# A change to a kernel

A Trainium2 kernel in raw Bass. Each change is traced through the code before it is run; then its result is given, and at the end why.

## The inputs

The reference program's inputs, by name, type and shape:

~~~text
x: float32 [8, 128, 128]
ctx_768: float32 [8, 128, 96]
mask_BxS_bf1: bool [8, 128]
mask_BxS2_bf1: bool [8, 128]
mask_BxS2_bk0: bool [8, 128]
L0_attn_Wq: float32 [128, 1024]
L0_attn_Wk: float32 [128, 1024]
L0_attn_Wv: float32 [128, 1024]
L0_attn_Wo: float32 [1024, 128]
L0_xattn_Wq: float32 [128, 512]
L0_xattn_Wk: float32 [96, 512]
L0_xattn_Wv: float32 [96, 512]
L0_xattn_Wout: float32 [512, 128]
L0_xattn_bout: float32 [128]
L0_ffn_router_w: float32 [8, 128]
L0_ffn_w1: float32 [8, 128, 512]
L0_ffn_b1: float32 [8, 512]
L0_ffn_w2: float32 [8, 512, 128]
L0_ffn_b2: float32 [8, 128]
L1_attn_Wq: float32 [16, 128, 64]
L1_attn_Wk: float32 [16, 128, 64]
L1_attn_Wv: float32 [16, 128, 64]
L1_attn_proj_w: float32 [128, 1024]
L1_attn_proj_b: float32 [128]
L1_xattn_Wq: float32 [128, 128]
L1_xattn_Wk: float32 [96, 128]
L1_xattn_Wv: float32 [96, 128]
L1_xattn_W_film_in: float32 [128, 256]
L1_xattn_b_film_in: float32 [256]
L1_xattn_W_film_out: float32 [128, 256]
L1_xattn_b_film_out: float32 [256]
L1_xattn_g_norm_in: float32 [128]
L1_xattn_b_norm_in: float32 [128]
L1_xattn_g_norm_out: float32 [128]
L1_xattn_b_norm_out: float32 [128]
L1_xattn_g_ffn: float32 [128]
L1_xattn_b_ffn: float32 [128]
L1_xattn_W1: float32 [128, 512]
L1_xattn_b1: float32 [512]
L1_xattn_W2: float32 [512, 128]
L1_xattn_b2: float32 [128]
L1_xattn_log_dt: float32 [128]
L1_xattn_A_re: float32 [128, 64]
L1_xattn_A_im: float32 [128, 64]
L1_xattn_C_re: float32 [128, 64]
L1_xattn_C_im: float32 [128, 64]
L1_xattn_D_skip: float32 [128]
L1_xattn_mod_gate: float32 []
L1_ffn_wqkv: float32 [2, 128, 1536]
L1_ffn_q_scale: float32 [2, 64]
L1_ffn_k_scale: float32 [2, 64]
L1_ffn_wo: float32 [2, 512, 128]
L1_ffn_ln_g: float32 [2, 128]
L1_ffn_ln_b: float32 [2, 128]
L1_ffn_w1: float32 [2, 128, 682]
L1_ffn_b1: float32 [2, 682]
L1_ffn_w2: float32 [2, 341, 128]
L1_ffn_b2: float32 [2, 128]
L2_attn_Wq: float32 [128, 128]
L2_attn_bq: float32 [128]
L2_attn_Wk: float32 [128, 128]
L2_attn_bk: float32 [128]
L2_attn_Wv: float32 [128, 128]
L2_attn_bv: float32 [128]
L2_attn_Wo: float32 [128, 128]
L2_attn_bo: float32 [128]
L2_attn_rel_k_emb: float32 [257, 8]
L2_attn_rel_v_emb: float32 [257, 8]
L2_xattn_Wq: float32 [128, 128]
L2_xattn_Wk: float32 [96, 128]
L2_xattn_Wv: float32 [96, 128]
L2_xattn_Wo: float32 [128, 128]
L2_ffn_gate_w: float32 [128, 8]
L2_ffn_w1: float32 [8, 128, 512]
L2_ffn_w2: float32 [8, 512, 128]
L3_attn_Wq_down: float32 [128, 1024]
L3_attn_Wk_down: float32 [128, 1024]
L3_attn_Wv_down: float32 [128, 1024]
L3_attn_Wq_up_c: float32 [64, 4]
L3_attn_Wq_up_e: float32 [64, 4]
L3_attn_Wk_up_c: float32 [64, 4]
L3_attn_Wk_up_e: float32 [64, 4]
L3_attn_Wv_up: float32 [64, 8]
L3_attn_Wc: float32 [128, 128]
L3_xattn_ln_x_g: float32 [96]
L3_xattn_ln_x_b: float32 [96]
L3_xattn_ln_l_g: float32 [128]
L3_xattn_ln_l_b: float32 [128]
L3_xattn_qn_g: float32 [64]
L3_xattn_kn_g: float32 [64]
L3_xattn_Wq: float32 [128, 128]
L3_xattn_Wkv: float32 [256, 96]
L3_xattn_Wlkv: float32 [256, 128]
L3_xattn_Wo: float32 [128, 128]
L3_xattn_bo: float32 [128]
L3_ffn_w_g: float32 [128, 8]
L3_ffn_c_fc: float32 [8, 128, 512]
L3_ffn_c_proj: float32 [8, 512, 128]
~~~

## The kernel

This version passes the check below. Parts that the changes do not touch are left out, as marked.

~~~python
import itertools
from contextlib import ExitStack
import numpy as np
import concourse.bass as bass
from concourse import mybir
LAYERS = (0, 1, 2, 3, 4, 5, 6, 7, 8, 9, 10, 11)
ALU = mybir.AluOpType
ACT = mybir.ActivationFunctionType
F32 = mybir.dt.float32
BF16 = mybir.dt.bfloat16
AX_X = mybir.AxisListType.X
ds = bass.ds
P = 128
B = 8
PAIRS = B // 2
D = 128
CTX = 96
BANK = 512
# ... lines 19 to 21 left out
    def __init__(self, sem, names, base=0):
        self.sem, self.names, self.now, self.base = sem, list(names), 0, base
        self.last_turn, self.left_out = None, []
        assert len(set(self.names)) == len(self.names)
    def leave_out(self, turn, names):
        self.last_turn, self.left_out = turn, [n for n in names if n in self.names]
# ... lines 28 to 42 left out
    def at(self, name, it=0):
        place = self.names.index(name)
        if isinstance(it, int) and it == self.last_turn:
            place -= sum(n in self.left_out for n in self.names[:place])
        return (it + 1) * len(self.names) + (self.base + place + 1)
class Core:
    def __init__(self, nc, ctx):
        self.nc, self.ctx, self.counts = nc, ctx, {}
# ... lines 51 to 61 left out
        self.counts[name].base = self.counts[name].raised
# ... lines 63 to 87 left out
        self.tensor, self.at = tensor, 0
    def take(self, *shape):
        n = int(np.prod(shape))
        ap = self.tensor[:, self.at:self.at + n]
        self.at += n
        assert self.at <= self.tensor.shape[1], self.at
        if len(shape) == 2:
            ap = ap.rearrange("p (a b) -> p a b", a=shape[0])
        if len(shape) == 3:
            ap = ap.rearrange("p (a b c) -> p a b c", a=shape[0], b=shape[1])
        return ap
def for_heads(bias, n=4):
    return bias.unsqueeze(1).broadcast_to([bias.shape[0], n, bias.shape[1]])
def layer_l0_xattn(core, tag, w):
    nc, ps, norm = core.nc, core.ps, NormInBlock(core)
    H, K = 8, 64
    CH = H * K // P
# ... lines 105 to 110 left out
    shift, prob = c.take(2, BANK), c.take(H, P)
# ... lines 112 to 114 left out
    rows = lambda n: slice(K * n, K * n + K)
    half = lambda h: slice(h * BANK, h * BANK + BANK)
    (ones_set, x_out, biased, filled, emptied, scores, tops, shifted, turned, exped, valued, inverse, normed, added) = (
        core.count(n) for n in (
            "ones_set", "x_out", "x_biased", "bank_filled", "bank_emptied", "attn_scores", "attn_tops", "attn_shifted",
            "attn_turned", "attn_exped", "attn_valued", "attn_inverse", "attn_normed", "attn_added"))
# ... lines 121 to 295 left out
        self.sem, self.raised, self.base = sem, 0, 0
    def up(self, by=1):
        self.raised += by
        return by
    def at(self, n, by=1):
        return self.base + (n + 1) * by
class NormInBlock:
    EVENTS = ("stats", "aggr", "eps", "rstd", "xn", "turned")
    def __init__(self, core, src=None, out=None, earlier=None):
        self.core, self.nc = core, core.nc
        self.src, self.out = core.x if src is None else src, core.xn if out is None else out
        self.halves = 0 if earlier is None else earlier.halves + 2
        counts = [core.count(f"norm_{n}") for n in self.EVENTS] if earlier is None else earlier.counts
        self.counts = counts
# ... lines 310 to 315 left out
        nc, core, half = self.nc, self.core, B // 2
# ... lines 317 to 326 left out
        core, half = self.core, B // 2
# ... lines 328 to 338 left out
        core, half = self.core, B // 2
        pool.wait_ge(self.eps.sem, self.half(self.eps, h))
        rows = slice(half * h, half * h + half)
# ... lines 342 to 349 left out
class SmallHeads:
    STEPS = 2 * B
    EVENTS = ("scores", "tops", "shifted", "turned", "exped", "valued", "outs", "back", "inverse", "normed",
              "turned_out", "outT", "projected", "added")
    def __init__(self, core, c, wo, more=None, o=None):
        self.core, self.nc, self.wo = core, core.nc, wo
# ... lines 356 to 360 left out
        self.shift, self.top = c.take(4, BANK), c.take(4, 4)
# ... lines 362 to 503 left out
def layer_l2_xattn(core, tag, w):
    nc, ps, norm = core.nc, core.ps, NormInBlock(core)
# ... lines 506 to 509 left out
    ones_set, keys_made, values_made, keys_out, keys_read, keys_out1, values_out, x_out, queries_made, queries_out = (
        core.count(n) for n in ("ones_set", "keys_made", "values_made", "keys_out", "keys_read",
                                                "keys_out1", "values_out", "x_out", "queries_made", "queries_out"))
# ... lines 513 to 583 left out
def layer_l3_attn(core, tag, w):
    nc, ps, norm = core.nc, core.ps, NormInBlock(core)
# ... lines 586 to 593 left out
    (ones_set, eff_made, eff_out, x_out, made, rotated, k_summed, q_summed, keys_out, values_made, values_out) = (
        core.count(n) for n in ("ones_set", "eff_made", "eff_out", "x_out", "made", "rotated",
                                                "k_summed", "q_summed", "keys_out", "values_made", "values_out"))
    half = lambda h: slice(h * BANK, h * BANK + BANK)
    ORDER = (("k", eff_k[:, 0, :]), ("ks", eff_k[:, 1, :]), ("q", eff_q[:, 0, :]), ("qs", eff_q[:, 1, :]))
    with nc.Block(tag, no_gpsimd_drain=True) as block:
# ... lines 600 to 651 left out
        def _(act):
# ... lines 653 to 668 left out
            for h in range(2):
                act.wait_ge(k_summed.sem, k_summed.at(h))
                for i in range(4):
                    nc.scalar.activation(sm.km[:, i, half(h)], keys[:, half(h)], ACT.Identity,
                                         scale=of_four[:, i:i + 1]).then_inc(keys_out.sem, keys_out.up())
# ... lines 674 to 690 left out
class Link:
    def __init__(self, eng, chain):
        self.eng, self.chain, self.n = eng, chain, 0
    def __call__(self, *instructions):
        for ins in instructions:
            ins.then_inc(self.chain.sem, self.chain.up())
            self.n += 1
        self.eng.wait_ge(self.chain.sem, self.chain.at(self.n - 1))
# ... lines 699 to 703 left out
        self.core, self.nc, self.tag = core, core.nc, tag
# ... lines 705 to 707 left out
        self.picks, self.before = [c.take(B, 8) for _ in range(2)], [c.take(B, 8) for _ in range(2)]
        self.chain, self.scored, self.shifted, self.exped, self.picked, self.counted, self.done = (
            core.count(f"route_{n}") for n in ("chain", "logits", "shifted", "exp", "picks", "counts", "by_token"))
    def scores(self, n=0):
        at = 64 * n
# ... lines 713 to 745 left out
class RouteToPlaces(Route):
    CAP = int(2 * 1.25 * B * P // 8)
    CAP += CAP % 2
    FIRST, LAST = 2, 6
    ROWS = (LAST - FIRST) * CAP
# ... lines 751 to 762 left out
        self.left, self.kept = [c.take(B, 16) for _ in range(2)], [c.take(B, 8) for _ in range(2)]
# ... lines 764 to 770 left out
    def pe_counts(self, pe, k):
        nc, ones, counts = self.nc, self.core.ones[:, :], self.scores(k)
# ... lines 773 to 791 left out
    def dve_place(self, dve, link, k):
        nc, some, mine = self.nc, slice(self.FIRST, self.LAST), self.of(k)
        counts, kept, spots = self.by_batch(self.scores(k)), self.kept[k], self.spots[:, self.of(k), :]
# ... lines 795 to 802 left out
    def dve(self, dve):
        nc, val, prob, kept = self.nc, self.val, self.prob, self.kept
# ... lines 805 to 832 left out
def mixture(core, tag, c, w1, w2, act_func, route, aside=None):
    nc, ps, x, norm = core.nc, core.ps, core.x, NormInBlock(core)
# ... lines 835 to 863 left out
            def up(u):
                e, h = u // 2, u % 2
                if h == 0:
                    pe.wait_ge(loads[e % 2].sem, loads[e % 2].at(e // 2, 32))
                for i in range(HC):
                    if u > 0:
                        pe.wait_ge(up_out.sem, up_out.at((u - 1) * HC + i))
                    nc.tensor.matmul(ps[UP_BANKS[i]][:, :], wa[e % 2][:, i * P:(i + 1) * P], core.xnT[:, half(h)],
                                     start=True, stop=True).then_inc(up_made.sem, up_made.up())
# ... lines 873 to 964 left out
def layer_l3_ffn(core, tag, w, w1, w2):
    nc, ps, x, norm = core.nc, core.ps, core.x, NormInBlock(core)
# ... lines 967 to 969 left out
    CAP, FIRST, LAST, ROWS = route.CAP, route.FIRST, route.LAST, route.ROWS
# ... lines 971 to 1040 left out
            def up(j):
                e, h = jobs[j]
                pe.wait_ge(load_of(e).sem, load_of(e).at(0, 32) if e < 2 else load_of(e).at(0, 64))
                tokens = takenT[:, (e - FIRST) * CAP:(e - FIRST) * CAP + CAP] if h is None else core.xnT[:, half(h)]
                for i in range(HC):
                    if j > 0:
                        pe.wait_ge(up_out.sem, up_out.at((j - 1) * HC + i))
                    nc.tensor.matmul(ps[UP_BANKS[i]][:, 0:N(j)], wa[:, e, i * P:(i + 1) * P], tokens,
                                     start=True, stop=True).then_inc(up_made.sem, up_made.up())
# ... lines 1050 to 1176 left out
def layer_l0_ffn(core, tag, w, w1, w2):
    nc, ps, norm = core.nc, core.ps, NormInBlock(core)
    E, HC = 8, 4
    CAP = int(P * 2.0 / E) + 1
    N = B * CAP
    PARTS = ((0, 3), (3, 6), (6, 8))
# ... lines 1183 to 1191 left out
    own, left, top = c.take(P)[0:64, :], c.take(P)[0:64, :], c.take(8)[0:64, :]
# ... lines 1193 to 1196 left out
     weighed, gathered, copied, up, gelu, down, down_out, filled, emptied, spread, added) = (
        core.count(n) for n in (
            "route_chain", "route_logits", "route_shifted", "route_exp", "route_by_token", "route_by_expert",
            "route_chosen", "route_gates", "route_picks", "route_counts", "x_out", "rows_loaded", "attn_tops",
            "attn_shifted", "attn_scores", "qk_out", "attn_projected", "attn_exped", "attn_valued", "attn_outs",
            "bank_filled", "bank_emptied", "attn_turned", "attn_added"))
    turns = [("given", k, h) for k in range(3) for h in range(2)] + [("out", k, h) for k in range(3) for h in range(2)]
    at = {1: {0: turns[0], 1: turns[1]}, 2: {0: turns[2], 1: turns[3]}, 3: {0: turns[4], 1: turns[5]},
          5: {0: turns[6], 1: turns[7]}, 7: {0: turns[8], 1: turns[9]}, 9: {0: turns[10], 1: turns[11]}}
    spread_at = {6: 0, 8: 1, 10: 2}
    with nc.Block(tag, no_gpsimd_drain=True) as block:
# ... lines 1208 to 1222 left out
        def _(pe):
# ... lines 1224 to 1248 left out
            def turn(task):
# ... lines 1250 to 1253 left out
                first, last = PARTS[k]
# ... lines 1255 to 1369 left out
def layer_l0_attn(core, tag, w):
    nc, ps, norm = core.nc, core.ps, NormInBlock(core)
    CH, K = 8, 64
# ... lines 1373 to 1376 left out
    top, tot, inv = c.take(2, CH), c.take(2, CH), c.take(2, CH)
# ... lines 1378 to 1383 left out
        core.count(n) for n in (
            "x_out", "keys_out1", "keys_out", "keys_made", "attn_tops", "attn_exped", "attn_turned", "qk_out",
            "exped_left", "queries_made", "queries_out", "attn_shifted", "attn_scores", "attn_inverse", "attn_normed",
            "attn_valued", "attn_outs", "attn_projected", "attn_added"))
    with nc.Block(tag, no_gpsimd_drain=True) as block:
# ... lines 1389 to 1494 left out
        def _(dve):
# ... lines 1496 to 1506 left out
            for s in range(B + 2):
                if s < B:
# ... lines 1509 to 1512 left out
                    nc.vector.reciprocal(inv[:, s % 2, :], tot[:, s % 2, :]).then_inc(inverse.sem, inverse.up())
# ... lines 1514 to 1532 left out
def layer_l1_attn(core, tag, w):
    nc, ps, norm = core.nc, core.ps, NormInBlock(core)
    H, K, UNITS, STEPS = 16, 64, B // 2, 2 * B
# ... lines 1536 to 1542 left out
    shift, prob = c.take(2, BANK), c.take(8, P)
# ... lines 1544 to 1548 left out
    rows = lambda n: slice(K * n, K * n + K)
# ... lines 1550 to 1552 left out
        core.count(n) for n in (
            "ones_set", "x_out", "bank_filled", "bank_emptied", "v_stored", "v_loaded0", "v_loaded1",
            "attn_scores", "attn_tops", "attn_shifted", "attn_turned", "attn_exped", "attn_valued", "attn_inverse",
            "attn_normed", "attn_added"))
# ... lines 1557 to 1569 left out
    with nc.Block(tag, no_gpsimd_drain=True) as block:
# ... lines 1571 to 1596 left out
        def _(pe):
# ... lines 1598 to 1603 left out
            def project(u, m):
# ... lines 1605 to 1609 left out
                else:
                    weight, first = (wq, 4 * (m - 4)) if m < 8 else (wk, 4 * (m - 8))
# ... lines 1612 to 1621 left out
            for n in TURNS:
                if 0 <= n < STEPS:
                    for i in range(2):
                        pe.wait_ge(shifted.sem, shifted.at(2 * n + i))
                        if n > 0:
                            pe.wait_ge(exped.sem, exped.at(2 * (n - 1) + i))
# ... lines 1628 to 1659 left out
                if 0 <= n < STEPS:
# ... lines 1661 to 1665 left out
                    for i in range(2):
                        if n > 0:
                            pe.wait_ge(normed.sem, normed.at(2 * (n - 1) + i))
                        pe.wait_ge(exped.sem, exped.at(2 * n + i))
# ... lines 1670 to 1686 left out
        def _(act):
# ... lines 1688 to 1692 left out
            def empty(u, m):
# ... lines 1694 to 1699 left out
                else:
                    dst, first, scale = (qT, 4 * (m - 4), K ** -0.5) if m < 8 else (kT, 4 * (m - 8), 1.0)
# ... lines 1702 to 1709 left out
            for n in TURNS:
                if 0 <= n < STEPS:
                    for i in range(2):
                        act.wait_ge(turned.sem, turned.at(2 * n + i))
                        nc.scalar.activation(prob[:, 4 * i:4 * i + 4, :], by_head(ps[T_BANKS[i]][:, :]), ACT.Exp) \
                            .then_inc(exped.sem, exped.up())
# ... lines 1716 to 1732 left out
        def _(dve):
# ... lines 1734 to 1737 left out
            for n in range(-1, STEPS):
# ... lines 1739 to 1748 left out
                if n >= 0:
                    for i in range(2):
                        dve.wait_ge(valued.sem, valued.at(2 * n + i))
                        out = ps[O_BANKS[i]][:, 0:4 * (K + 1)].rearrange("p (h k) -> p h k", k=K + 1)
                        nc.vector.reciprocal(inv[:, i, :], out[:, :, K]).then_inc(inverse.sem, inverse.up())
# ... lines 1754 to 1763 left out
        super().__init__(core, out=out)
        self.first, self.chained = core.count("norm_first"), core.count("chained")
    def pool(self, pool, h):
        core, tt, rows = self.core, self.nc.gpsimd.tensor_tensor, slice(B // 2 * h, B // 2 * (h + 1))
# ... lines 1768 to 1777 left out
def layer_l3_xattn(core, tag, w):
    nc, ps = core.nc, core.ps
    H, K, STEPS = 2, 64, B // 2
# ... lines 1781 to 1789 left out
    shift, prob = c.take(2, BANK), c.take(8, P).rearrange("p (h n) t -> p h n t", h=2)
# ... lines 1791 to 1797 left out
    rows = lambda h: slice(K * h, K * h + K)
# ... lines 1799 to 1805 left out
        core.count(n) for n in (
            "ones_set", "qk_turned", "keys_out1", "keys_made", "values_made", "values_out", "squared", "reduced",
            "summed", "rooted", "united", "turned_half", "keys_out", "x_out", "x_biased", "qk_made", "made_squared",
            "made_reduced", "made_clamped", "made_rooted", "added_half", "keys_read", "queries_out", "queries_made",
            "qk_out", "attn_scores", "attn_tops", "attn_shifted", "attn_turned", "attn_exped", "attn_valued",
            "attn_inverse", "attn_normed", "attn_turned_out", "attn_outT", "attn_projected", "attn_added"))
    TURNS = range(-2, STEPS + 1)
    with nc.Block(tag, no_gpsimd_drain=True) as block:
# ... lines 1814 to 1832 left out
        def _(pe):
# ... lines 1834 to 1847 left out
            def make(s):
                if s == 0:
                    pe.wait_ge(values_out.sem, values_out.at(1))
# ... lines 1851 to 1865 left out
            for s in TURNS:
# ... lines 1867 to 1903 left out
                if 0 <= s < STEPS:
                    for h in range(H):
                        pe.wait_ge(shifted.sem, shifted.at(2 * s + h))
                        if s > 0:
                            pe.wait_ge(exped.sem, exped.at(2 * (s - 1) + h))
# ... lines 1909 to 1921 left out
                if 0 <= s < STEPS:
# ... lines 1923 to 1925 left out
                    for h in range(H):
                        pe.wait_ge(exped.sem, exped.at(2 * s + h))
# ... lines 1928 to 1934 left out
        def _(act):
# ... lines 1936 to 1945 left out
            for n in range(2):
                act.wait_ge(values_made.sem, values_made.at(n))
                nc.scalar.copy(vaug[:, in_half(n), 0, :, 0:K],
                               ps[4 + n][:, :].rearrange("p (b h k) -> p b h k", b=4, h=2)) \
                    .then_inc(values_out.sem, values_out.up())
# ... lines 1951 to 1954 left out
            for s in TURNS:
# ... lines 1956 to 1969 left out
                if s == -1:
                    for n in range(2):
                        act.wait_ge(keys_turned.sem, keys_turned.at(n))
                        nc.scalar.activation(kT[:, in_half(n), 0:P], ps[n][:, :].rearrange("p (b t) -> p b t", b=4),
                                             ACT.Copy, scale=gk).then_inc(keys_out.sem, keys_out.up())
# ... lines 1975 to 1977 left out
                if 0 <= s < STEPS:
                    for h in range(H):
                        act.wait_ge(turned.sem, turned.at(2 * s + h))
                        nc.scalar.activation(prob[:, h, :, :], ps[2 + h][:, :].rearrange("p (n t) -> p n t", n=4), ACT.Exp,
                                             scale=K ** -0.5) \
                            .then_inc(exped.sem, exped.up())
# ... lines 1984 to 1989 left out
        def _(dve):
# ... lines 1991 to 2002 left out
            for s in TURNS:
                if 0 <= s - 1 < STEPS:
                    dve.wait_ge(valued.sem, valued.at(s - 1))
                    out = ps[6][:, 0:4 * (K + 1)].rearrange("p (n k) -> p n k", k=K + 1)
                    nc.vector.reciprocal(inv, out[:, :, K]).then_inc(inverse.sem, inverse.up())
# ... lines 2008 to 2049 left out
def layer_l2_attn(core, tag, w):
    nc, ps, norm = core.nc, core.ps, NormInBlock(core)
# ... lines 2052 to 2066 left out
        rows = slice(32 * j, 32 * j + 32)
# ... lines 2068 to 2081 left out
    with nc.Block(tag, no_gpsimd_drain=True) as block:
        @block.gpsimd
        def _(pool):
# ... lines 2085 to 2096 left out
            nc.gpsimd.tensor_tensor(core.x[:, :, :], core.x[:, :, :], bo.unsqueeze(1).broadcast_to([P, B, D]),
                                    ALU.add).then_inc(x_biased.sem, x_biased.up())
# ... lines 2099 to 2103 left out
        def _(pe):
# ... lines 2105 to 2120 left out
            for r in range(ROUNDS):
                pe.wait_ge(built_act.sem, built_act.at(2 * r + 1))
                pe.wait_ge(built_dve.sem, built_dve.at(2 * r + 1))
                if r == 0:
                    pe.wait_ge(values_out.sem, values_out.at(1))
# ... lines 2126 to 2176 left out
            for step in range(B + 2):
# ... lines 2178 to 2184 left out
                if 1 <= step <= B:
                    pe.wait_ge(relv_summed.sem, relv_summed.at(step - 1))
# ... lines 2187 to 2234 left out
        def _(dve):
# ... lines 2236 to 2246 left out
            for h in range(2):
                dve.wait_ge(values_made.sem, values_made.at(h))
                nc.vector.tensor_tensor(sm.values_in(h), ps[2 + h][:, :].rearrange("p (b h d) -> p b h d", b=4, h=16),
                                        bv.rearrange("p (h d) -> p h d", d=8).unsqueeze(1).broadcast_to([P, 4, 16, 8]),
                                        ALU.add).then_inc(values_out.sem, values_out.up())
# ... lines 2252 to 2273 left out
            for step in range(B + 2):
# ... lines 2275 to 2286 left out
                if step == 2:
                    dve.wait_ge(x_biased.sem, x_biased.at(0))
                if step >= 2:
                    sm.dve_add(dve, step - 2, step - 2)
def layer_l1_ffn(core, tag, w):
    nc, ps = core.nc, core.ps
    DEPTH, HID, H, K, HF = 2, 341, 8, 64, D // 2
# ... lines 2294 to 2303 left out
    qkT, shift, prob = c.take(2, 4, P), c.take(2, BANK), c.take(2, 4, P)
# ... lines 2305 to 2336 left out
    with nc.Block(tag, no_gpsimd_drain=True) as block:
# ... lines 2338 to 2393 left out
        def _(pe):
# ... lines 2395 to 2414 left out
            def project_values(d, b):
                g = 8 * d + b
                if b == 1:
                    pe.wait_ge(values_out.sem, values_out.at(g - 1))
                nc.tensor.matmul(ps[A_BANKS[0]][:, :], core.xnT[:, b * P:(b + 1) * P], wqkv[d][:, 2 * BANK:3 * BANK],
                                 start=True, stop=True).then_inc(values_made.sem, values_made.up())
            def turn_qk(g):
                for n in range(2):
                    pe.wait_ge(added_half.sem, added_half.at(2 * g + n))
                    if g > 0:
                        pe.wait_ge(exped.sem, exped.at(2 * (g - 1) + n))
# ... lines 2426 to 2429 left out
            def score(d, b):
                g = 8 * d + b
                pe.wait_ge(values_out.sem, values_out.at(min(g + 1, 8 * d + 7)))
# ... lines 2433 to 2479 left out
            def value(g):
# ... lines 2481 to 2484 left out
                for n in range(2):
                    pe.wait_ge(exped.sem, exped.at(2 * g + n))
# ... lines 2487 to 2490 left out
            def up(d, h, i):
                n, m = chunk_at(d, h, i), WIDTHS[i]
                if n >= 2:
                    pe.wait_ge(gated.sem, gated.at(n - 2))
                pe.wait_ge(taken.sem, taken.at(hand_at(d, (5, 8)[h])))
                for part in range(2):
                    mm = nc.tensor.matmul(ps[GATED_BANKS[h][i][part]][0:m, :],
                                          w1[d][:, part * HID + i * P:part * HID + i * P + m], xn2T[:, half(h)],
                                          start=True, stop=True)
                mm.then_inc(up_made.sem, up_made.up())
# ... lines 2501 to 2511 left out
            for d in range(DEPTH):
# ... lines 2513 to 2549 left out
                last = 8 * d + 7
# ... lines 2551 to 2563 left out
        def _(act):
# ... lines 2565 to 2574 left out
            def copy_values(g):
                act.wait_ge(values_made.sem, values_made.at(g))
                nc.scalar.copy(vaug[:, g % 3, :, 0:K], by_dim(ps[A_BANKS[0]][:, :])).then_inc(values_out.sem, values_out.up())
# ... lines 2578 to 2580 left out
            def take(d, n, bank):
                act.wait_ge(handed.sem, handed.at(hand_at(d, n)))
                if n > 0:
                    a = nc.scalar.activation(xn2T[:, (n - 1) * P:n * P], ps[bank][:, HF:HF + P], ACT.Identity,
                                             bias=lb[d], scale=lg[d])
                if n < B:
                    a = nc.scalar.copy(moved[:, n % 2, :], ps[bank][:, 0:HF])
                a.then_inc(taken.sem, taken.up())
            def scale(g):
# ... lines 2590 to 2609 left out
            for d in range(DEPTH):
# ... lines 2611 to 2624 left out
                for s in range(B):
# ... lines 2626 to 2638 left out
                    for n in range(2):
                        act.wait_ge(turned_s.sem, turned_s.at(2 * g + n))
                        nc.scalar.activation(prob[:, n, :, :], by_head(ps[T_BANKS[n]][:, :]), ACT.Exp) \
                            .then_inc(exped.sem, exped.up())
# ... lines 2643 to 2646 left out
                last = 8 * d + 7
# ... lines 2648 to 2661 left out
        def _(dve):
# ... lines 2663 to 2674 left out
            def divide(g):
                for n in range(2):
                    dve.wait_ge(valued.sem, valued.at(2 * g + n))
                    out = ps[O_BANKS[n]][:, 0:4 * (K + 1)].rearrange("p (h k) -> p h k", k=K + 1)
                    nc.vector.reciprocal(inv[:, n, :], out[:, :, K]).then_inc(inverse.sem, inverse.up())
# ... lines 2680 to 2716 left out
            def gate(d, h, i):
# ... lines 2718 to 2732 left out
            for d in range(DEPTH):
# ... lines 2734 to 2773 left out
                last = 8 * d + 7
# ... lines 2775 to 2789 left out
def conv_angles_act(core, act):
    nc, s = core.nc, core.ssm
    act.wait_ge(s.loaded, 16)
    nc.scalar.activation(s.dt, s.log_dt, ACT.Exp).then_inc(s.exped, 1)
    act.wait_ge(s.scaled, 1)
    nc.scalar.activation(s.er, s.ar, ACT.Exp).then_inc(s.exped, 1)
    act.wait_ge(s.scaled, 2)
    nc.scalar.activation(s.ang, s.ang, ACT.Sin).then_inc(s.sined, 1)
def conv_angles_dve(core, dve):
# ... lines 2799 to 2805 left out
    dve.wait_ge(s.exped, 1)
# ... lines 2807 to 2819 left out
    dve.wait_ge(s.exped, 2)
    dve.wait_ge(s.sined, 1)
def conv_kernels(core, pool, part):
# ... lines 2823 to 2835 left out
    def cmul(out, a, b):
# ... lines 2837 to 2840 left out
        link(tt(out[0], u[0], u[1], ALU.subtract), tt(out[1], u[2], u[3], ALU.add))
    def pair(v):
        return v[:, 0:N], v[:, N:2 * N]
    if part == 0:
# ... lines 2845 to 2856 left out
        while k < R:
            lo, hi = z[:, 0:k], z[:, k:2 * k]
            p = [x.unsqueeze(1).broadcast_to([P, k, N]) for x in pair(pw[:, at])]
# ... lines 2860 to 2866 left out
    for a in (range(0, 2), range(2, S - 1), range(S - 1, S))[part]:
        link(tt(prod, z, wa[:, a].unsqueeze(1).broadcast_to([P, R, 2 * N]), ALU.mult))
        h = N
        while h:
            out = prod[:, :, 0:h] if h > 1 else core.conv_kp[:, P - R * (a + 1):P - R * a][:, ::-1].unsqueeze(2)
# ... lines 2872 to 2876 left out
class StateSpace:
    def __init__(self, core):
        c = Carve(core.sbuf("ssm_sb", [P, 10 * SSM + 3]))
        self.inputs = c.tensor[:, 0:4 * SSM + 2]
# ... lines 2881 to 2885 left out
        self.loaded, self.chain, self.scaled, self.exped, self.sined, self.pool_chain = (
            core.sem(f"ssm_{n}") for n in ("loaded", "chain", "angles", "exp", "sin", "pool_chain"))
        self.pool_chain = Count(self.pool_chain)
def top_attention(core, tag, c, spare, toe, wq, wk, wv, film, film_bias, gate, g_in, b_in, u, scale_out, shift_out):
    nc, ps, norm = core.nc, core.ps, NormInBlock(core)
    H, K, TOP = 4, 32, 32
# ... lines 2892 to 2898 stand in the diff
    film_in = spare.take(2, P)
    var, rstd = c.take(B), c.take(B)
    carrier, minus_one = c.take(16), c.take(H)
    half = lambda h: slice(h * BANK, h * BANK + BANK)
    in_half = lambda h: slice(B // 2 * h, B // 2 * (h + 1))
# ... lines 2904 to 2915 stand in the diff
        def _(sp):
            sp.dma_start(core.conv_dram.ap(), core.conv_kp).then_inc(taps.sem, 16)
            sp.wait_ge(taps.sem, taps.base + 16)
# ... lines 2919 to 2924 left out
        def _(pool):
# ... lines 2926 to 2930 left out
            link = Link(pool, chained)
# ... lines 2932 to 2937 left out
            for h in range(2):
                pool.wait_ge(norm.xn.sem, norm.batch(norm.xn, B // 2 * h + B // 2 - 1))
                part = u[:, in_half(h), :]
                link(nc.gpsimd.tensor_tensor(part, core.xn[:, in_half(h), :],
                                             rstd[:, in_half(h)].unsqueeze(2).broadcast_to([P, B // 2, D]), ALU.mult))
                link(nc.gpsimd.tensor_tensor(part, part, every(g_in), ALU.mult))
                link(nc.gpsimd.tensor_tensor(part, part, every(b_in), ALU.add))
            def weigh(b):
                link(nc.gpsimd.tensor_tensor(weight, tot[:, b % 2, :], tot_left[:, b % 2, :], ALU.subtract))
# ... lines 2947 to 2971 stand in the diff
            for h in range(2):
                nc.tensor.matmul(ps[2 + h][:, :], wk[0:CTX, :], core.ctxT[0:CTX, half(h)], start=True, stop=True) \
                    .then_inc(keys_made.sem, keys_made.up())
# ... lines 2975 to 2985 left out
            for t in TURNS:
                if 0 <= t + 1 < B:
# ... lines 2988 to 2994 left out
                    nc.tensor.matmul(ps[b % 2][:, :].rearrange("p (h k) -> p h k", h=H), core.ones_bf[0:1, :],
                                     core.key_bias[0:1, b * P:(b + 1) * P].unsqueeze(1).broadcast_to([1, H, P]),
                                     start=True, stop=False)
                    nc.tensor.matmul(ps[b % 2][:, :], qT[:, b * P:(b + 1) * P],
                                     keys[:, b, :, :].rearrange("p h k -> p (h k)"), start=False, stop=True) \
                        .then_inc(scores.sem, scores.up())
                if t == -1:
# ... lines 3002 to 3023 stand in the diff
        def _(act):
            core.load_table(ACT.Exp)
            act.wait_ge(*core.w_loaded["l1_xattn"])
# ... lines 3027 to 3039 left out
            place_keys(0)
            queries(0)
            for t in TURNS:
# ... lines 3043 to 3052 stand in the diff
                    act.wait_ge(negated.sem, negated.at(t))
                    if t > 0:
                        act.wait_ge(differed.sem, differed.at(t - 1))
                    for h in range(H):
                        a = nc.scalar.activation(e[:, h, :], s[:, t % 2 * H + h, :], ACT.Exp,
                                                 bias=nmax[:, t % 2, h:h + 1], accum_out=tot[:, t % 2, h:h + 1])
                    a.then_inc(exped.sem, exped.up())
                if 0 <= t - 2 < B:
                    b = t - 2
                    act.wait_ge(film_made.sem, film_made.at(b))
# ... lines 3063 to 3073 stand in the diff
                    act.wait_ge(scores.sem, scores.at(b))
                    if b >= 2:
                        act.wait_ge(removed.sem, removed.at(4 * (b - 2)))
                    nc.scalar.copy(s[:, b % 2 * H:b % 2 * H + H, :].rearrange("p h k -> p (h k)"), ps[b % 2][:, :]) \
# ... lines 3078 to 3081 left out
                if t == 0:
                    for n in range(2):
                        act.wait_ge(values_made.sem, values_made.at(n))
                        nc.scalar.copy(v[:, in_half(n), :].rearrange("p b d -> p (b d)"), ps[4 + n][:, :]) \
                            .then_inc(values_out.sem, values_out.up())
                if 0 <= t - 1 < B:
                    b = t - 1
                    act.wait_ge(mean_made.sem, mean_made.at(b))
                    nc.scalar.copy(meanT, ps[2][:, 0:P]).then_inc(mean_out.sem, mean_out.up())
                    act.wait_ge(text_made.sem, text_made.at(b))
                    nc.scalar.copy(ctT, ps[3][:, 0:P]).then_inc(text_out.sem, text_out.up())
        @block.vector
        def _(dve):
            norm.dve(dve)
            for t in range(B):
                for r in range(TOP // 8):
                    here = slice(t % 2 * H, t % 2 * H + H)
                    src, top = (s[:, here], best0) if r == 0 else (left[:, here], best)
# ... lines 3100 to 3109 left out
                    if r == 0:
                        if t >= 2:
                            dve.wait_ge(exped_left.sem, exped_left.at(t - 2))
                        nc.vector.tensor_scalar(nmax[:, t % 2, :], best0[:, :, 0], -1.0, None, ALU.mult) \
                            .then_inc(negated.sem, negated.up())
                    else:
                        nc.vector.memset(carrier[:, at + 1:at + 2], 0.0)
# ... lines 3117 to 3122 stand in the diff
    mid = NormInBlock(core, c.take(B, D), core.xn)
    y = mid.src
    last = NormInBlock(core, u, core.xn, earlier=mid)
# ... lines 3126 to 3129 left out
    every = lambda a: a.unsqueeze(1).broadcast_to([P, B // 2, D])
    (convolved, copied, turned, modulated, shifted, biased, x_biased, x_out, up, gelu, down, summed, scaled, added) = (
        core.count(n) for n in (
            "attn_scores", "qk_out", "attn_turned", "attn_tops", "attn_shifted", "differed", "x_biased", "x_out",
            "attn_projected", "attn_exped", "attn_valued", "attn_inverse", "attn_outs", "attn_added"))
    with nc.Block(tag, no_gpsimd_drain=True) as block:
        @block.tensor
# ... lines 3137 to 3143 stand in the diff
                        pe.wait_ge(copied.sem, copied.at(g - 4))
                    for i in range(4):
                        for j in range(4):
# ... lines 3147 to 3150 left out
                if g > 0:
                    pe.wait_ge(copied.sem, copied.at(g - 1))
                    if g >= 3:
                        pe.wait_ge(modulated.sem, modulated.at(g - 3))
                    for i in range(4):
                        t = nc.tensor.transpose(ps[4 + (g - 1) % 2][:, i * P:(i + 1) * P],
                                                turns[:, (g - 1) % 2 * 4 + i, :], core.ident[:, :])
# ... lines 3158 to 3174 left out
        def _(act):
# ... lines 3176 to 3182 left out
            for h in range(2):
                act.wait_ge(mid.turned.sem, mid.half(mid.turned, h))
                nc.scalar.activation(core.xnT[:, half(h)], ps[6 + h][:, :], ACT.Identity, bias=bf, scale=gf) \
# ... lines 3186 to 3191 left out
        def _(pool):
            for h in range(2):
                nc.gpsimd.tensor_tensor(core.x[:, in_half(h), :], core.x[:, in_half(h), :], every(b_out), ALU.add) \
                    .then_inc(x_biased.sem, x_biased.up())
# ... lines 3196 to 3202 left out
            for h in range(2):
                last.pool(pool, h)
        @block.vector
        def _(dve):
            for g in range(GROUPS):
                dve.wait_ge(turned.sem, turned.at(g))
                by_bank = lambda a: a[:, :, 16 * g:16 * g + 16].rearrange("p b (i j) -> p i j b", j=4)
                out = ps[4 + g % 2][:, :].rearrange("p (i j b) -> p i j b", i=4, j=4)[:, :, :, 0:B]
# ... lines 3211 to 3216 stand in the diff
            for h in range(2):
                dve.wait_ge(shifted.sem, shifted.at(h))
                mid.dve_stats(dve, h)
            for h in range(2):
                mid.dve_xn(dve, h)
            for h in range(2):
# ... lines 3223 to 3227 left out
                last.dve_stats(dve, h)
                last.dve_xn(dve, h)
                part = core.xn[:, in_half(h), :]
                dve.wait_ge(last.xn.sem, last.batch(last.xn, B // 2 * h + B // 2 - 1))
                nc.vector.tensor_tensor(part, part, every(g_out), ALU.mult).then_inc(scaled.sem, scaled.up())
                dve.wait_ge(scaled.sem, scaled.at(h))
                dve.wait_ge(x_biased.sem, x_biased.at(h))
                nc.vector.tensor_tensor(core.x[:, in_half(h), :], core.x[:, in_half(h), :], part, ALU.add) \
                    .then_inc(added.sem, added.up())
def layer_l1_xattn(core, tag, w):
    c = Carve(core.scratch)
    wq, wk, wv = w.take(P), w.take(P), w.take(P)
    film, film_bias = w.take(4 * P), w.take(4 * P)
    w1, w2, b1, b2, gf, bf = w.take(4 * P), w.take(4, D), w.take(4), w.take(D), w.take(1), w.take(1)
    g_in, b_in, g_out, b_out = (w.take(D) for _ in range(4))
    gate = w.take(1)
    toe, u, scale_out, shift_out = c.take(D, P), c.take(B, D), c.take(B, D), c.take(B, D)
    start = c.at
    top_attention(core, f"{tag}_top", c, w, toe, wq, wk, wv, film, film_bias, gate, g_in, b_in, u, scale_out, shift_out)
    c.at = start
    state_space_out(core, f"{tag}_out", c, toe, u, scale_out, shift_out, w1, w2, b1, b2, gf, bf, g_out, b_out)
# ... lines 3249 to 3258 left out
def lay_weights(i):
    g = {k: np.asarray(v) for k, v in i.items()}
    every = lambda a: np.broadcast_to(a[None], (P, a.shape[0]))
# ... lines 3262 to 3268 left out
    cap, first, last = RouteToPlaces.CAP, RouteToPlaces.FIRST, RouteToPlaces.LAST
# ... lines 3270 to 3334 left out
def xpos_tables():
# ... lines 3336 to 3338 left out
    scale = ((half + 0.4 * 64) / (1.4 * 64))[None, :] ** ((t - P // 2) / 32.0)[:, None]
    cos, sin = np.tile(np.cos(fr), 2), np.concatenate([-np.sin(fr), np.sin(fr)], -1)
    scale = np.tile(scale, 2)
# ... lines 3342 to 3346 left out
def build(nc, x_in, ctx_in, ctxk_in, masks_in, text_in, ssm_in, out, weights, experts):
    names = [LAYER_NAMES[n] for n in LAYERS]
    with ExitStack() as ctx:
# ... lines 3350 to 3395 left out
        with nc.Block("start", no_gpsimd_drain=True) as block:
            @block.sync
            def _(sp):
                sp.dma_start(core.ssm.inputs, ssm_in).then_inc(core.ssm.loaded, 16)
# ... lines 3400 to 3409 left out
                sp.dma_start(core.taken_dram[0:n * P, :].rearrange("(t p) d -> p t d", p=P),
                             core.zeros[:, :].unsqueeze(1).broadcast_to([P, n, D])).then_inc(core.taken_cleared, 16)
# ... lines 3412 to 3418 left out
            def _(pool):
# ... lines 3420 to 3437 left out
                nc.gpsimd.memset(core.ident[:, :], 0.0).then_inc(prepared, 1)
                nc.gpsimd.memset(core.ones[:, :], 1.0).then_inc(prepared, 1)
# ... lines 3440 to 3488 left out
~~~

## The check

Each version is built for the chip and then run in the instruction-level simulator with its race detector on. The run must end, and the outputs must be finite and agree with the reference within bounds. A version can fail by a data race, a semaphore race, a deadlock, NaN or inf, wrong values, a read of memory that it has not written, or a refusal by the build. The simulator fills memory that was never written with NaN and refuses most reads of bytes that still belong to an earlier tile.

## Change 1, to the kernel above

~~~diff
--- before.py
+++ after.py
@@ -2892,7 +2892,8 @@
     keys = spare.take(B * H, P).rearrange("p (b h) k -> p b h k", h=H)
     qT, v = c.take(B * P), c.take(B, P)
     s, left = c.take(2 * H, P), c.take(2 * H, P)
-    e, e_left = c.take(H, P), c.take(H, P)
+    e = c.take(H, P)
+    e_left = [c.take(H, P), core.xnT[:, 0:H * P].rearrange("p (h k) -> p h k", h=H)]
     best0, best = c.take(H, 8), c.take(H, 8)
     nmax, tot, tot_left, weight = c.take(2, H), c.take(2, H), c.take(2, H), c.take(H)
     meanT, ctT = c.take(P), c.take(P)
@@ -2904,12 +2905,14 @@
     every = lambda a: a.unsqueeze(1).broadcast_to([P, B // 2, D])
     (cleared, keys_made, keys_out, values_made, values_out, x_out, queries_made, queries_out, chained, inputs,
      scores, copied, tops, removed, negated, exped, exped_left, kept, differed,
-     mean_made, mean_out, text_made, text_out, film_made, film_out, modulated, taps, rows) = (
+     mean_made, mean_out, text_made, text_out, film_made, film_out, modulated, taps, rows, last_kept, last_steps) = (
         core.count(n) for n in (
             "ones_set", "keys_made", "keys_out", "values_made", "values_out", "x_out", "queries_made", "queries_out",
             "chained", "inputs_ready", "attn_scores", "qk_out", "attn_tops", "removed", "negated", "attn_exped",
             "exped_left", "kept", "differed", "attn_turned", "mean_out",
-            "attn_valued", "attn_outs", "attn_projected", "film_out", "inputs_modulated", "taps_stored", "rows_loaded"))
+            "attn_valued", "attn_outs", "attn_projected", "film_out", "inputs_modulated", "taps_stored", "rows_loaded",
+            "last_kept", "last_steps"))
+    LAST = B - 1
     TURNS = range(-1, B + 2)
     with nc.Block(tag, no_gpsimd_drain=True) as block:
         @block.sync
@@ -2947,25 +2950,27 @@
                 link(nc.gpsimd.tensor_tensor(weight, weight, minus_one, ALU.pow))
                 link(nc.gpsimd.tensor_scalar(weight, weight, core.text_on[:, b:b + 1], 1.0 / H, ALU.mult, ALU.mult))
             for t in TURNS:
-                if 0 <= t - 1 < B:
+                if 0 <= t - 1 < LAST:
+                    left_out = e_left[(t - 1) % 2]
                     pool.wait_ge(exped.sem, exped.at(t - 1))
                     pool.wait_ge(exped_left.sem, exped_left.at(t - 1))
-                    if t - 2 >= 0:
-                        pool.wait_ge(mean_made.sem, mean_made.at(t - 2))
-                    nc.gpsimd.tensor_tensor(e_left, e, e_left, ALU.subtract).then_inc(differed.sem, differed.up())
+                    nc.gpsimd.tensor_tensor(left_out, e, left_out, ALU.subtract).then_inc(differed.sem, differed.up())
                     weigh(t - 1)
                     pool.wait_ge(differed.sem, differed.at(t - 1))
-                    nc.gpsimd.tensor_tensor(e_left, e_left, weight.unsqueeze(2).broadcast_to([P, H, P]), ALU.mult) \
+                    nc.gpsimd.tensor_tensor(left_out, left_out, weight.unsqueeze(2).broadcast_to([P, H, P]), ALU.mult) \
                         .then_inc(kept.sem, kept.up())
                 if 0 <= t - 2 < B:
                     b = t - 2
+                    if b < LAST:
+                        pool.wait_ge(film_out.sem, film_out.at(4 * b))
+                        nc.gpsimd.tensor_tensor(u[:, b, :], u[:, b, :], film_in[:, 0, :], ALU.mult) \
+                            .then_inc(inputs.sem, inputs.up())
+                        pool.wait_ge(film_out.sem, film_out.at(4 * b + 1))
+                        pool.wait_ge(inputs.sem, inputs.at(b))
+                        nc.gpsimd.tensor_tensor(u[:, b, :], u[:, b, :], film_in[:, 1, :], ALU.add) \
+                            .then_inc(modulated.sem, modulated.up())
                     pool.wait_ge(film_out.sem, film_out.at(4 * b + 3))
-                    nc.gpsimd.tensor_tensor(u[:, b, :], u[:, b, :], film_in[:, 0, :], ALU.mult) \
-                        .then_inc(inputs.sem, inputs.up())
                     nc.gpsimd.tensor_tensor(shift_out[:, b, :], shift_out[:, b, :], core.xn[:, b, :], ALU.add)
-                    pool.wait_ge(inputs.sem, inputs.at(b))
-                    nc.gpsimd.tensor_tensor(u[:, b, :], u[:, b, :], film_in[:, 1, :], ALU.add) \
-                        .then_inc(modulated.sem, modulated.up())
         @block.tensor
         def _(pe):
             pe.wait_ge(*core.w_loaded["l1_xattn"])
@@ -3002,22 +3007,25 @@
                     queries(1)
                 if 0 <= t - 1 < B:
                     b = t - 1
-                    pe.wait_ge(kept.sem, kept.at(b))
+                    if b == 0:
+                        pe.wait_ge(values_out.sem, values_out.at(1))
+                    if b >= 2:
+                        pe.wait_ge(film_out.sem, film_out.at(4 * (b - 2) + 3))
+                    nc.tensor.matmul(ps[4 + b % 2][:, :], core.ones[0:1, :], film_bias[0:1, :], start=True, stop=False)
+                    if b < LAST:
+                        pe.wait_ge(kept.sem, kept.at(b))
+                    else:
+                        pe.wait_ge(last_kept.sem, last_kept.at(0))
                     if b > 0:
                         pe.wait_ge(mean_out.sem, mean_out.at(b - 1))
-                    else:
-                        pe.wait_ge(values_out.sem, values_out.at(1))
                     for h in range(H):
-                        m = nc.tensor.matmul(ps[2][:, 0:P], e_left[:, h, :], core.ident[:, :],
+                        m = nc.tensor.matmul(ps[2][:, 0:P], e_left[b % 2][:, h, :], core.ident[:, :],
                                              start=(h == 0), stop=(h == H - 1), is_transpose=True)
                     m.then_inc(mean_made.sem, mean_made.up())
                     pe.wait_ge(mean_out.sem, mean_out.at(b))
                     nc.tensor.matmul(ps[3][:, 0:P], v[:, b, :], meanT, start=True, stop=True) \
                         .then_inc(text_made.sem, text_made.up())
                     pe.wait_ge(text_out.sem, text_out.at(b))
-                    if b >= 2:
-                        pe.wait_ge(film_out.sem, film_out.at(4 * (b - 2) + 3))
-                    nc.tensor.matmul(ps[4 + b % 2][:, :], core.ones[0:1, :], film_bias[0:1, :], start=True, stop=False)
                     nc.tensor.matmul(ps[4 + b % 2][:, :], ctT, film, start=False, stop=True) \
                         .then_inc(film_made.sem, film_made.up())
         @block.scalar
@@ -3043,10 +3051,10 @@
                 if 0 <= t - 1 < B:
                     b = t - 1
                     act.wait_ge(removed.sem, removed.at(4 * b + 3))
-                    if b > 0:
-                        act.wait_ge(mean_made.sem, mean_made.at(b - 1))
+                    if b > 1:
+                        act.wait_ge(mean_made.sem, mean_made.at(b - 2))
                     for h in range(H):
-                        a = nc.scalar.activation(e_left[:, h, :], left[:, b % 2 * H + h, :], ACT.Exp,
+                        a = nc.scalar.activation(e_left[b % 2][:, h, :], left[:, b % 2 * H + h, :], ACT.Exp,
                                                  bias=nmax[:, b % 2, h:h + 1], accum_out=tot_left[:, b % 2, h:h + 1])
                     a.then_inc(exped_left.sem, exped_left.up())
                 if 0 <= t < B:
@@ -3063,11 +3071,11 @@
                     if b > 0:
                         act.wait_ge(modulated.sem, modulated.at(b - 1))
                     bank = ps[4 + b % 2]
-                    for n, out in enumerate((film_in[:, 0, :], scale_out[:, b, :])):
-                        nc.scalar.activation(out, bank[:, n * P:(n + 1) * P], ACT.Identity, scale=gate,
+                    for n, (scale, shift) in enumerate(((film_in[:, 0, :], film_in[:, 1, :]),
+                                                        (scale_out[:, b, :], shift_out[:, b, :]))):
+                        nc.scalar.activation(scale, bank[:, n * P:(n + 1) * P], ACT.Identity, scale=gate,
                                              bias=core.ones[:, 0:1]).then_inc(film_out.sem, film_out.up())
-                    for n, out in enumerate((film_in[:, 1, :], shift_out[:, b, :])):
-                        nc.scalar.activation(out, bank[:, (2 + n) * P:(3 + n) * P], ACT.Copy, scale=gate) \
+                        nc.scalar.activation(shift, bank[:, (2 + n) * P:(3 + n) * P], ACT.Copy, scale=gate) \
                             .then_inc(film_out.sem, film_out.up())
                 if 0 <= t + 1 < B:
                     b = t + 1
@@ -3117,6 +3125,21 @@
                     for h in range(H):
                         m = nc.vector.match_replace(left[:, t % 2 * H + h, :], top[:, h, :], src[:, h, :], -FLT_MAX)
                     m.then_inc(removed.sem, removed.up())
+            step, last = Link(dve, last_steps), e_left[LAST % 2]
+            dve.wait_ge(kept.sem, kept.at(LAST - 1))
+            dve.wait_ge(exped.sem, exped.at(LAST))
+            dve.wait_ge(exped_left.sem, exped_left.at(LAST))
+            step(nc.vector.tensor_tensor(weight, tot[:, LAST % 2, :], tot_left[:, LAST % 2, :], ALU.subtract))
+            step(nc.vector.reciprocal(weight, weight))
+            step(nc.vector.tensor_scalar(weight, weight, core.text_on[:, LAST:B], 1.0 / H, ALU.mult, ALU.mult),
+                 nc.vector.tensor_tensor(last, e, last, ALU.subtract))
+            nc.vector.tensor_tensor(last, last, weight.unsqueeze(2).broadcast_to([P, H, P]), ALU.mult) \
+                .then_inc(last_kept.sem, last_kept.up())
+            dve.wait_ge(film_out.sem, film_out.at(4 * LAST))
+            step(nc.vector.tensor_tensor(u[:, LAST, :], u[:, LAST, :], film_in[:, 0, :], ALU.mult))
+            dve.wait_ge(film_out.sem, film_out.at(4 * LAST + 1))
+            nc.vector.tensor_tensor(u[:, LAST, :], u[:, LAST, :], film_in[:, 1, :], ALU.add) \
+                .then_inc(last_kept.sem, last_kept.up())
 def state_space_out(core, tag, c, toe, u, scale_out, shift_out, w1, w2, b1, b2, gf, bf, g_out, b_out):
     nc, ps = core.nc, core.ps
     GROUPS, HC = D // 16, 4
@@ -3137,7 +3160,8 @@
         def _(pe):
             rows, inputs = core.counts["rows_loaded"], core.counts["inputs_modulated"]
             pe.wait_ge(rows.sem, rows.base + 128)
-            pe.wait_ge(inputs.sem, inputs.at(B - 1))
+            pe.wait_ge(inputs.sem, inputs.at(B - 2))
+            pe.wait_ge(core.counts["last_kept"].sem, core.counts["last_kept"].at(1))
             for g in range(GROUPS + 1):
                 if g < GROUPS:
                     if g >= 4:
@@ -3211,6 +3235,7 @@
                 nc.vector.tensor_tensor(by_bank(y), out, by_bank(scale_out), ALU.mult) \
                     .then_inc(modulated.sem, modulated.up())
             dve.wait_ge(modulated.sem, modulated.at(GROUPS - 1))
+            dve.wait_ge(x_biased.sem, x_biased.at(0))
             for h in range(2):
                 nc.vector.tensor_tensor(y[:, in_half(h), :], y[:, in_half(h), :], shift_out[:, in_half(h), :], ALU.add) \
                     .then_inc(shifted.sem, shifted.up())
~~~

### Trace

1. The hunks, in order.
 - Carve: `e_left` becomes a list: one carved [P,H,P] tile plus a view of `core.xnT[:, 0:512]`.
 - Counts: `last_kept`, `last_steps` added; `LAST = 7`.
 - Pool: batches 0..6 only for the subtract/multiply; the `mean_made` wait goes; u modulation for b<7 is moved ahead of the `film_out 4b+3` wait, with the add on `film_out.at(4b+1)`; the shift_out add comes last.
 - PE: film_bias matmul moves before the transposes; batch 7 waits `last_kept.at(0)`.
 - ACT: `e_left[b % 2]`, wait `mean_made.at(b - 2)` for b>1; film evacuation order becomes scale_in, shift_in, scale_out, shift_out.
 - DVE: a tail does batch 7's difference, weight, product and u modulation.
 - Next block, PE: waits `inputs.at(6)` and `last_kept.at(1)`. Next block, DVE: waits `x_biased.at(0)`.

2. Film evacuation order. Four `film_out` increments per batch: 4b film_in[0], 4b+1 film_in[1], 4b+2 scale_out, 4b+3 shift_out. Bank columns: n=0 scale from 0:P, shift from 2P:3P; n=1 scale P:2P, shift 3P:4P. The old code read shift n from (2+n)P, so the mapping is unchanged. Pool's first multiply at 4b reads film_in[0]; its add at 4b+1 reads film_in[1]. Both match.

3. film_in reuse: ACT for batch b waits `modulated.at(b - 1)`. For b=7 that is modulated.at(6), the seventh increment; Pool raises seven (b 0..6). Reached. `inputs.up()` also seven; next block waits `inputs.at(B - 2)`, index 6. But does that wait cover the add into u? The block's `inputs` here is `core.counts["inputs_modulated"]`, which is the `modulated` name: position 26 in the name list maps "inputs_modulated" to `modulated`. So it covers the second add. `last_kept.at(1)` covers batch 7's add. Good. The bases: `count` resets base in `core.count`, and state_space_out does not call count on "last_kept" in the printed names, so at(1) still refers to this block.

4. Does Pool's in-place multiply then add wait? `inputs.wait inputs.at(b)` is kept. The ACT waiting for modulated only covers film_in, which both ops read; the add ends after the multiply. Good.

5. xnT as e_left[1]. Columns 0:512 are half 0 of xnT. Readers: `queries(0)` and `queries(1)` on PE presumably read xnT; queries(0) reads half(0). First write to e_left[1]: ACT at t=2, b=1, after `removed.at(7)`. Is it ordered after PE's queries(0) read? ACT itself runs `queries(0)` before TURNS, evacuating queries_made, thus after waiting the matmul. Then batch 0's scores need qT. So the read is finished on the same engine's observed wait. Chain: queries(0) matmul → ACT wait → e_left[1] write. Closed. queries(1) reads half 1, disjoint. Other xnT users: state_space_out ACT writes `core.xnT[:, half(h)]` after mid.turned, in the next block; the PE reads of e_left[1] (batch 7 transposes) precede film_made, film_out and the block end. Closed. xnT dtype: the projection matmuls pair it with fp32-looking weights; batch 0's `e_left` transposes into ps[2] with core.ident. If xnT were BF16 an is_transpose matmul would mismatch; `core.ones_bf` is named for bf16 while xnT is not, and wk with core.ctxT share the plain naming. The dtype declaration is left out; ACT evacuates xnT from fp32 ps elsewhere.

6. e_left[0]/[1] recycling. ACT batch b waits mean_made.at(b-2), last reader of that slot's previous tenant. For b=0,1 no previous tenant. Pool's write for batch b follows exped_left.at(b), itself after mean_made(b-2); so the removed Pool wait is covered. Does ACT's batch b wait deadlock? At t=b+1 it needs mean_made(b-2), which PE issues at t=b-1, needing kept(b-2) and mean_out(b-3). mean_out(b-3) is in ACT turn t=b-2, earlier. Fine.

7. `e` stays single. ACT writes e(t) after `differed.at(t - 1)`: for t=7, differed.at(6), raised seven times. Good. DVE tail reads e after exped.at(7). Good. `tot_left[:, b%2]`: ACT batch 7 writes slot 1, last read by Pool weigh(5). ACT's e_left write for batch 7 waits mean_made(5), from kept(5), whose multiply reads weight after `link` on weigh(5). Covered. tot slot for t=7 is written after differed(6); weigh(5) precedes differed(6) on Pool with its link waited. Covered.

8. `weight` sharing. DVE waits kept.at(6), the Pool multiply that reads weight, so DVE's write is ordered. tot and exped waits are present. `step` waits each chain. The third step raises two increments and waits at(n-1): both. The multiply then reads weight and last, both waited. Arithmetic: Pool computes pow(weight, -1) then times text_on/H; DVE uses reciprocal. Same. If exped minus left is zero? The same risk as before. Does `Link` share `self.n` with counts' base? Count is fresh, at(0) upward: after three calls n=1,2,4; last 5. Consistent. The reciprocal's raising is on DVE and the waiting is DVE only.

9. DVE tail product: written `last` in place, then last_kept 1; PE waits at(0). The second last_kept increment needs film_out(28), after PE film_made(7), after last_kept(0). Both increments from DVE in order; the wait at 1 can be met only by the first. Good. DVE's u add waits `step` after the multiply, and film_out 4*7+1. u[:,7] was written last by Pool's normalisation before TURNS; those `link` calls are waited on Pool, and DVE saw kept.at(6), later on Pool. Ordered. Batch 7's subtract writes `last` after exped_left.at(7).

10. PE film_bias hoist. ps[4+b%2] at b=0: values_out.at(1) waited, meaning both ACT value copies of ps[4], ps[5] are done. b=1 covered likewise. b>=2: film_out 4(b-2)+3, last reader of that bank. start=True there, then matmuls to ps[2] and ps[3] in other banks, then accumulate stop=True. Nothing else in ps[4..5] in between. Deadlock: film_out(b-2) is in ACT turn t=b, PE at t=b+1. ACT's turn order at t=b: e_left(b-1), exp(b), film(b-2), scores copy b+1, mean/text(b-1). film(b-2) needs modulated(b-3), Pool turn b-1. Fine. ACT's film(7) at t=9 precedes nothing it needs.

11. ps[2]/ps[3] at b=0: the removed else branch carried values_out.at(1), now hoisted earlier. ps[2], ps[3] keys were evacuated by place_keys before; place_keys(1) lies in unprinted ACT lines before the values copy at t==0 or not; values_out order is unchanged either way, and it is still waited before the transposes.

12. Pool order at a turn: previously product (t-1) then u(t-2); unchanged. Pool at t=8 skips batch 7's product, does u(6), then t=9 waits film_out.at(31), adds shift_out[:,7]. ACT film(6) at t=8 depends on modulated(5), earlier. DVE tail waits kept(6), in Pool turn 7. ACT exped(7) at t=7, exped_left(7) at t=8. No cycle.

13. Shift_out add by Pool has no increment. Formerly the add sat before the u add, whose wait on `inputs` covered only the multiply; now it is the last Pool instruction of each batch. Who orders it before the next block's readers? Block end with no_gpsimd_drain leaves Pool undrained. DVE reads shift_out in the next block after `x_biased.at(0)`, the newly added wait: Pool's next-block x add, after the shift_out adds on the same queue. Does an increment of a later Pool instruction imply the earlier one is complete? The Trainium skill calls the Pool queue strict FIFO per Q7 core and each instruction completes when all eight cores signal; each core finishes its share of N before N+1, so a completed x add implies the earlier one is complete on every core. x_biased.at(0) is the first x add, after batch 7's shift_out add. Closed for DVE. core.xn is also read by that add, and the next block writes core.xn via mid; mid's DVE work comes after the shifted add, behind the same wait. Closed.

14. next-block name `last_kept` on PE and DVE scratch: state_space_out's `c` is reset to `start`, so mid's buffer y overlays qT. y's first write waits `turned`, from PE after `inputs.at(6)` and last_kept.at(1), behind film(7). Pool's reads of e tiles end with kept(6), which DVE waited. `film_in` and weight live in Pool reads ended before modulated(6). Closed.

15. Operand legality: DVE reads/writes SBUF tiles starting at partition 0; scalar operand text_on[:, 7:8] is [P,1]. `last` for LAST%2=1 is the xnT view, 3-D. Two DVE inputs start at partition 0. The count of semaphores rises by two; the total in use is not printed. SBUF growth is none, since the second slot aliases xnT.

16. Weighing: the riskiest access is the untracked shift_out add, closed by `dve.wait_ge(x_biased.sem, x_biased.at(0))`; the second is xnT reuse, closed by ACT's own evacuation of queries(0). The unprinted xnT dtype and semaphore total leave some residue. The forecast is a pass.

Verdict before the run: it passes the check (chance of passing: 77 in 100).

### Result

The version passed the check. It also gave the right result on a Trainium2 chip.

## Why change 1 passed

A near version failed with a data race:

~~~text
RaceCondition: Single-core race (core 0)
READ(scratch) without proper synchronization with prior op WRITE(scratch) which is Pool instruction #279, but this READ is only synchronized with Pool instructions through #278.
Prior Instruction I-4496 :  PL TensorTensor wait:S[film_out]>=28 out=[dt.float32@scratch_set+19200:[[25088, 128], [1, 128]]] in=[dt.float32@scratch_set+19200:[[25088, 128], [1, 128]], dt.float32@xn_set+768:[[1024, 128], [1, 128]]] op=AluOpType.add 
[cut]
~~~

From that version to this one:

~~~diff
--- before.py
+++ after.py
@@ -3236,4 +3236,5 @@
                     .then_inc(modulated.sem, modulated.up())
             dve.wait_ge(modulated.sem, modulated.at(GROUPS - 1))
+            dve.wait_ge(x_biased.sem, x_biased.at(0))
             for h in range(2):
                 nc.vector.tensor_tensor(y[:, in_half(h), :], y[:, in_half(h), :], shift_out[:, in_half(h), :], ALU.add) \
~~~

The easiest place to break was `shift_out`. Pool's `nc.gpsimd.tensor_tensor(shift_out[:, b, :], shift_out[:, b, :], core.xn[:, b, :], ALU.add)` raises no semaphore. The change makes it Pool's last instruction of each batch, for batches 0 to 6 after the `u` add that raises `modulated`. PE's waits on `inputs.at(B - 2)` and `last_kept.at(1)` therefore cover Pool only as far as batch 6's `u` add.

DVE's `y` add reads `shift_out` in the next block. The line `dve.wait_ge(x_biased.sem, x_biased.at(0))` orders it: Pool's first add to `core.x` follows both late adds. The Trainium skill gives each Q7 core a strict FIFO and completes an instruction only when all eight cores have signalled, so that increment implies both adds are done.

The near version differs only by that line. Its message names Pool #279, waiting `film_out` >= 28, which is `film_out.at(4 * 6 + 3)`. Offset 19200 is `shift_out` at 18432 (16384 + 1024 + 1024) plus 768, so batch 6. The read was synchronized through #278, likely batch 6's `u` add. The cut message does not name the reader; it is likely the h = 1 `y` add, which covers batches 4 to 7. Batch 7's add was equally uncovered.

The trace in hindsight. Step 13 decided it: it found the `shift_out` add without an increment and closed it with the added `x_biased.at(0)` wait. The near version's message confirms that this wait is needed. Step 5 rested on left-out lines for the dtype of `core.xnT` and the body of `queries`, steps 10 and 11 on left-out uses of the banks, and step 15 on an unprinted semaphore total; the build and simulator pass settles those doubts for this version, and the chip run gave the right result.

To carry over. When an instruction that raises no semaphore is moved behind the increment that used to follow it on its queue, look for its readers, in the next block too, and for a wait on a later increment from that same queue.
